# Deeper software pipeline of the conv phase: one more step of lag between quantise, conv, combine and the x1 transposes on ACT, DVE and PE

A Trainium2 kernel in raw Bass, reviewed for correctness before it was run.

## The reference

~~~python
import numpy as np
import jax
import jax.numpy as jnp
def _softmax(x, axis=-1):
    return jax.nn.softmax(x, axis=axis)
def _gelu(x):
    return jax.nn.gelu(x, approximate=True)
def _silu(x):
    return jax.nn.silu(x)
def _sigmoid(x):
    return jax.nn.sigmoid(x)
def _layernorm(x, axis=-1, eps=1e-5):
    m = jnp.mean(x, axis=axis, keepdims=True)
    v = jnp.var(x, axis=axis, keepdims=True)
    return (x - m) / jnp.sqrt(v + eps)
def _scatter_add(tgt, idx, src, axis=0):
    return tgt.at[idx].add(src)
def _segment_sum(src, seg, n):
    return jax.ops.segment_sum(src, seg, n)
kernel_name = 'mk_conv_preact_d2_conv_nchw32_e1a23c'
def setup_inputs(seed: int = 0):
    np.random.seed(seed)
    _w = jnp.asarray
    def _rec_inputs():
        import jax
        import jax.numpy as jnp
        _gk = jax.random.key(seed)
        x = -7.109e-05 + 0.9999 * jax.random.normal(jax.random.fold_in(_gk, 1), (8, 32, 512, 512), jnp.float32)
        return x
    x = _rec_inputs()
    def _L0_conv_setup():
        import jax, jax.numpy as jnp
        import numpy as np
        from jax import lax
        MAXV = 127.0
        def _quantize_per_tensor(t):
            s = jnp.max(jnp.abs(t))
            q = jnp.clip(jnp.round(t * (MAXV / s)), -MAXV, MAXV)
            return (q, s)
        key = jax.random.key(seed)
        k1, k2, k3 = jax.random.split(key, 3)
        x = jax.random.normal(k1, (8, 32, 512, 512), dtype=jnp.float32)
        weight = jax.random.normal(k2, (32, 32, 3, 3), dtype=jnp.float32) * 0.06
        bias = jax.random.normal(k3, (32,), dtype=jnp.float32) * 0.05
        return {'x': x, 'weight': weight, 'bias': bias}
    _L0_conv_all = _L0_conv_setup()
    _L0_conv_in = {k: v for k, v in _L0_conv_all.items() if k in ('weight', 'bias', )}
    del _L0_conv_all
    def _L1_conv_setup():
        import jax, jax.numpy as jnp
        import numpy as np
        B, DV, NX, NY = (8, 32, 256, 256)
        KX, KY = (16, 16)
        key = jax.random.key(seed)
        k1, k2, k3 = jax.random.split(key, 3)
        x = jax.random.normal(k1, (B, DV, NX, NY), dtype=jnp.float32)
        R_real = jax.random.uniform(k2, (DV, DV, 2 * KX, KY), dtype=jnp.float32)
        R_imag = jax.random.uniform(k3, (DV, DV, 2 * KX, KY), dtype=jnp.float32)
        return {'x': x, 'R_real': R_real, 'R_imag': R_imag}
    _L1_conv_all = _L1_conv_setup()
    _L1_conv_in = {k: v for k, v in _L1_conv_all.items() if k in ('R_real', 'R_imag', )}
    del _L1_conv_all
    return {
        "x": x,
        "L0_conv_weight": _L0_conv_in["weight"],
        "L0_conv_bias": _L0_conv_in["bias"],
        "L1_conv_R_real": _L1_conv_in["R_real"],
        "L1_conv_R_imag": _L1_conv_in["R_imag"],
    }
def reference(x, L0_conv_weight, L0_conv_bias, L1_conv_R_real, L1_conv_R_imag):
    import jax
    import jax.numpy as jnp
    def _L0_conv_ref(x, weight, bias):
        import jax, jax.numpy as jnp
        import numpy as np
        from jax import lax
        MAXV = 127.0
        def _quantize_per_tensor(t):
            s = jnp.max(jnp.abs(t))
            q = jnp.clip(jnp.round(t * (MAXV / s)), -MAXV, MAXV)
            return (q, s)
        qx, sx = _quantize_per_tensor(x)
        qw, sw = _quantize_per_tensor(weight)
        out = lax.conv_general_dilated(qx, qw, window_strides=(1, 1), padding=((1, 1), (1, 1)), dimension_numbers=('NCHW', 'OIHW', 'NCHW'))
        out = out * (sx * sw / (MAXV * MAXV))
        return out + bias.reshape(1, -1, 1, 1)
    def _L1_conv_ref(x, R_real, R_imag):
        import jax, jax.numpy as jnp
        import numpy as np
        B, DV, NX, NY = (8, 32, 256, 256)
        KX, KY = (16, 16)
        nX, nY = (x.shape[-2], x.shape[-1])
        kX = R_real.shape[2] // 2
        kY = R_real.shape[3]
        xf = jnp.fft.rfft2(x, norm='ortho')
        ix = jnp.concatenate([jnp.arange(kX), nX - kX + jnp.arange(kX)])
        xc = xf[:, :, ix, :kY]
        R = jax.lax.complex(R_real, R_imag)
        y = jnp.einsum('ijab,ejab->eiab', R, xc)
        out_f = jnp.zeros_like(xf).at[:, :, ix, :kY].set(y)
        return jnp.fft.irfft2(out_f, s=(nX, nY), norm='ortho')
    def _gn(v, G=16, eps=1e-5):
        B_, C_, H_, W_ = v.shape
        g = v.reshape(B_, G, C_ // G, H_, W_)
        m = jnp.mean(g, axis=(2, 3, 4), keepdims=True)
        s = jnp.var(g, axis=(2, 3, 4), keepdims=True)
        return ((g - m) / jnp.sqrt(s + eps)).reshape(v.shape)
    def _ln_c(v, eps=1e-6):
        m = jnp.mean(v, axis=1, keepdims=True)
        s = jnp.var(v, axis=1, keepdims=True)
        return (v - m) / jnp.sqrt(s + eps)
    def _ln_t(v, eps=1e-5):
        m = jnp.mean(v, axis=-1, keepdims=True)
        s = jnp.var(v, axis=-1, keepdims=True)
        return (v - m) / jnp.sqrt(s + eps)
    def _to_tokens(v):
        B_, C_, H_, W_ = v.shape
        return v.reshape(B_, C_, H_ * W_).transpose(0, 2, 1)
    def _from_tokens(t, like):
        B_, C_, H_, W_ = like.shape
        return t.transpose(0, 2, 1).reshape(B_, C_, H_, W_)
    x = x + _L0_conv_ref(_gn(x), L0_conv_weight, L0_conv_bias)
    x = x + _L1_conv_ref(_gn(x), L1_conv_R_real, L1_conv_R_imag)
    return x
_drawn_inputs = setup_inputs
def setup_inputs(seed=0):
    import zlib
    import numpy as np
    out = dict(_drawn_inputs(seed))
    spreads = {}
    factors = {}
    for name, (base, spread) in spreads.items():
        noise = np.random.default_rng([zlib.crc32(name.encode()), seed]).standard_normal(out[name].shape)
        drawn = base * np.exp(spread * noise) if base else spread * noise
        out[name] = jnp.asarray(drawn.astype(out[name].dtype))
    for name, factor in factors.items():
        out[name] = (out[name] * factor).astype(out[name].dtype)
    return out
~~~

## The kernel before

This version passed the check below.

Parts that the change does not touch are left out, as marked.

~~~python
import numpy as np
import concourse.bass as bass
from concourse import mybir
from contextlib import ExitStack
F32 = mybir.dt.float32
BF16 = mybir.dt.bfloat16
ALU = mybir.AluOpType
ACT = mybir.ActivationFunctionType
AXX = mybir.AxisListType.X
ds = bass.ds
C = 32
HW = 512
GC = 2
NG = C // GC
KM = 16
NJ = 4
MAGIC = 12582912.0
QMAX = 127.0
EPS = 1e-5
WP = HW + 4
NS = KM + 1
NK = 2 * NS
def build(nc, x, wt, bias, rt, eh, ew, gj, ei, ident, mean, gsel, bsel, comb, gsum, gbc, pavg, out):
    B = x.shape[0]
    NT = B * NG
    GT = B * C
    FT = GC * HW * HW // 128
    NCH = HW // 16
    T = B * NCH
    SL = 8
    TB = NCH
    HF = 2 * HW
    FC = NJ * HW
    x1 = nc.dram_tensor("x1_scratch", [B, C, HW, HW], F32, kind="Internal").ap()
# ... lines 35 to 40 left out
    with ctx:
        def sb(name, shape, dt=F32):
            return ctx.enter_context(nc.sbuf_tensor(name, shape, dt))
        def sem(name):
            return ctx.enter_context(nc.semaphore(name))
# ... lines 46 to 66 left out
        stat = sb("stat", [128, 4 * NT])
        ssq = sb("ssq", [128, 2 * TB])
        wst = sb("wst", [128, 2 * 3 * C])
        wq = sb("wq", [128, 2 * 3 * C], BF16)
# ... lines 71 to 80 left out
        ps = [ctx.enter_context(nc.psum_tensor(f"ps{k}", [128, 2048], F32)) for k in range(2)]
# ... lines 82 to 176 left out
        NCONST = 12
        block = ctx.enter_context(nc.Block())
        @block.sync
        def _(sp):
# ... lines 181 to 191 left out
            def load(t):
                b, m = divmod(t, TB)
                for r in range(4):
                    sp.dma_start(xslot(t % SL)[32 * r:32 * r + 32, :].rearrange("p (g w) -> p g w", g=4),
                                 x_rows[b, m, r]).then_inc(s_x_in[t % SL], 16)
            def store(t):
                b, m = divmod(t, TB)
                for r in range(4):
                    sp.dma_start(x1_rows[b, m, r],
# ... lines 201 to 206 left out
            for t in range(T):
                sp.wait_ge(s_ev, 2 * t + 2)
                store(t)
                if t and t + 7 < T:
                    sp.wait_ge(s_x_out[(t - 1) % SL], ((t - 1) // SL + 1) * 64)
                    sp.wait_ge(s_t, 4 * t)
# ... lines 213 to 220 left out
                if k == 4:
                    sp.wait_ge(s_mx, KM)
                sp.dma_start(xslot(k), x1_chan[k]).then_inc(s_e_in[k], 16)
            with sp.Fori(1, GT // SL) as i:
                for k in range(SL):
                    sp.wait_ge(s_e_out[k], i * 16)
                    sp.dma_start(xslot(k), x1_chan[ds(i * SL + k, 1)].rearrange("o p f -> (o p) f")).then_inc(
                        s_e_in[k], 16)
            for k in range(SL):
                sp.wait_ge(s_e_out[k], (GT // SL) * 16)
        @block.gpsimd
        def _(pool):
            nc.gpsimd.memset(wst[:], 0.0).then_inc(s_wst0, 1)
            pool.wait_ge(s_wst0, 1)
            wm = wst[:].rearrange("p (a v m) -> p a v m", a=2, v=3)
            for a in range(2):
                for kh in range(3):
                    pool.dma_start(wm[32 * (kh + a):32 * (kh + a) + 32, a], wt[:, kh]).then_inc(s_wl, 16)
            for r in range(4):
                pool.dma_start(bcol[32 * r:32 * r + 32, :], bias).then_inc(s_wl, 16)
            pool.dma_start(brow[:], bias.rearrange("c o -> o c")).then_inc(s_wl, 16)
        NWL = (6 + 4 + 1) * 16
        def col(k, p=128):
            return sc[0:p, k:k + 1]
        def st(n, c):
            return stat[:, ds(c + n * NT, 1)] if not isinstance(c, int) else stat[:, n * NT + c:n * NT + c + 1]
        @block.scalar
        def _(act):
            def group_sum(k, landed, n):
                act.wait_ge(s_g_in[k], landed)
                act.activation(junk_a, gslot(k), ACT.Identity, accum_out=st(0, n)).then_inc(s_asum, 1)
            def squares(k, n, free):
                act.wait_ge(s_mean, n + 1)
                act.activation(st(1, n), bank(k)[:, 0:1], ACT.Copy).then_inc(s_nmean, 1)
                act.wait_ge(s_nmean, n + 1)
                if free:
                    act.wait_ge(s_max, n - 1)
                act.activation(sqs[:, k % 2], gslot(k), ACT.Square, bias=st(1, n),
                               accum_out=st(2, n)).then_inc(s_sq, 1)
            for k in range(4):
                if k % 2 == 0:
                    group_sum(k, 16, k)
                if k:
                    squares(k - 1, k - 1, k - 1 >= 2)
            with act.Fori(1, NT // 4) as i:
                for k in range(4):
                    if k % 2 == 0:
                        group_sum(k, i * 16 + 16, i * 4 + k)
                    squares((k - 1) % 4, i * 4 + (k - 1), True)
            squares(3, NT - 1, True)
            act.wait_ge(s_f1d, 1)
            act.activation(sc[0:NT, 7:9], sc[0:NT, 5:7], ACT.Sqrt).then_inc(s_f1a, 1)
            def scaled(t):
                b = t // TB
                act.wait_ge(s_x_in[t % SL], (t // SL + 1) * 64)
                if t >= 2:
                    act.wait_ge(s_r, t - 1)
                act.activation(u[:, t % 2, 0:HF], xslot(t % SL)[:, 0:HF], ACT.Identity,
                               bias=qtab[:, 2 * B + b:2 * B + b + 1],
                               scale=qtab[:, B + b:B + b + 1]).then_inc(s_ua, 1)
            def turned(t, v):
                act.wait_ge(s_t, 4 * t + v + 1)
                if t >= 2 and v == 0:
                    act.wait_ge(s_w, t - 1)
                act.activation(xt[:, t % 2, v], bank(4 + v % 2), ACT.Copy).then_inc(s_te, 1)
            def squared(t):
                b, m = divmod(t, TB)
                act.wait_ge(s_ev, 2 * t + 2)
                if t >= 2 * TB and m == 0:
                    act.wait_ge(s_dc, b - 1)
                act.activation(junk_q, xslot(t % SL), ACT.Square, bias=qtab[:, 3 * B + b:3 * B + b + 1],
                               accum_out=ssq[:, (b % 2) * TB + m:(b % 2) * TB + m + 1]).then_inc(s_ss, 1)
            def w_copied(t):
                b, m = divmod(t, TB)
                act.wait_ge(s_w, t + 1)
                if b and m == 3:
                    act.wait_ge(s_vt, 8 * b)
                act.activation(vbuf[:, (m - 3) * 128:(m + 1) * 128], bank(6), ACT.Copy).then_inc(s_ve, 1)
            def h_copied(b):
                act.wait_ge(s_hs, b + 1)
                if b:
                    act.wait_ge(s_x2, b)
                act.activation(dbuf[:], bank(7), ACT.Copy).then_inc(s_dd, 1)
            def root(b):
                act.wait_ge(s_vr, b + 1)
                act.activation(col(7), col(5), ACT.Sqrt).then_inc(s_rt, 1)
            act.wait_ge(s_qt, 1)
            for i in range(T + 14):
                e = i - (TB + 4)
                if i < T:
                    scaled(i)
                if 5 <= i and i - 5 < T and (i - 5) % 4 == 3:
                    w_copied(i - 5)
                if e >= 5 and (e - 5) % TB == 0:
                    h_copied((e - 5) // TB)
                if 3 <= i and i - 3 < T:
                    turned(i - 3, 0)
                    turned(i - 3, 1)
                    squared(i - 3)
                    turned(i - 3, 2)
                    turned(i - 3, 3)
                if e >= 8 and (e - 8) % TB == 0:
                    root((e - 8) // TB)
            def mixed_copy(n):
                act.wait_ge(s_mx, n + 1)
                if n >= 2:
                    act.wait_ge(s_mt, n - 1)
                act.activation(ymixv(n, 1, 0, 0), mixv(n, 1, 0), ACT.Copy)
                act.activation(ymixv(n, 1, 0, 1), mixv(n, 1, 1), ACT.Copy)
                act.activation(ymixv(n, 1, 1, 0), mixv(n, 1, 1), ACT.Copy)
                act.activation(ymixv(n, 1, 1, 1), mixv(n, 1, 0), ACT.Copy, scale=-1.0).then_inc(s_mea, 1)
            def turned_copy(n):
                act.wait_ge(s_mt, n + 1)
                act.activation(tmixv(n, 1, 0), turnv(n, 1, 0), ACT.Copy)
                act.activation(tmixv(n, 1, 1), turnv(n, 1, 1), ACT.Copy).then_inc(s_mta, 1)
            for n in range(KM):
                mixed_copy(n)
                if n:
                    turned_copy(n - 1)
            turned_copy(KM - 1)
            def z_weights(k, t):
                for o in (0, 64):
                    last = act.activation(yz[0:2 * KM, 128 * (k % 2) + o:128 * (k % 2) + o + 64],
                                          tmix[:, ds(t * 64, 64)], ACT.Copy)
                last.then_inc(s_tz, 1)
            def z_first(k, t):
                act.wait_ge(s_z, t + 1)
                act.activation(z12[:, k % 2], bank(4 + k % 2), ACT.Copy).then_inc(s_z1, 1)
                act.wait_ge(s_z1, t + 1)
                act.activation(z13[0:64, k % 2], z12[0:64, k % 2], ACT.Copy).then_inc(s_z1c, 1)
            def e_store(k, t):
                act.wait_ge(s_add, t * 2 + 2)
                act.dma_start(out_chan[ds(t, 1)].rearrange("o p f -> (o p) f"), xslot(k)).then_inc(s_e_out[k], 16)
            act.wait_ge(s_mta, KM)
            act.wait_ge(s_bz, 1)
            z_weights(0, 0)
            z_weights(1, 1)
            for k in range(SL):
                z_first(k, k)
                if k >= 2:
                    e_store(k - 2, k - 2)
                z_weights(k, k + 2)
            with act.Fori(1, GT // SL - 1) as i:
                for k in range(SL):
                    z_first(k, i * SL + k)
                    e_store((k - 2) % SL, i * SL + (k - 2))
                    z_weights(k, i * SL + (k + 2))
            for k in range(SL):
                t = GT - SL + k
                z_first(k, t)
                e_store((k - 2) % SL, t - 2)
                if t + 2 < GT:
                    z_weights(k, t + 2)
            e_store(6, GT - 2)
            e_store(7, GT - 1)
        @block.vector
        def _(dve):
            chain = [0]
            def link(ins):
                chain[0] += 1
                ins.then_inc(s_dch, 1)
                dve.wait_ge(s_dch, chain[0])
            link(nc.vector.memset(ones_s[:], 1.0))
            def group_sum(k, landed, n):
                dve.wait_ge(s_g_in[k], landed)
                nc.vector.scalar_tensor_tensor(out=junk_v, in0=gslot(k)[:, 0:FT // 2], scalar=0.0,
                                               in1=gslot(k)[:, FT // 2:FT], op0=ALU.add, op1=ALU.add,
                                               accum_out=st(0, n)).then_inc(s_dsum, 1)
            def largest(k, n):
                dve.wait_ge(s_sq, n + 1)
                nc.vector.tensor_reduce(st(3, n), sqs[:, k % 2], AXX, ALU.max).then_inc(s_max, 1)
            for k in range(4):
                if k % 2:
                    group_sum(k, 16, k)
                if k:
                    largest(k - 1, k - 1)
            with dve.Fori(1, NT // 4) as i:
                for k in range(4):
                    if k % 2:
                        group_sum(k, i * 16 + 16, i * 4 + k)
                    largest((k - 1) % 4, i * 4 + (k - 1))
            largest(3, NT - 1)
            def newton(n, w):
                v, r, t, y = (sc[0:n, c:c + w] for c in (5, 7, 9, 11))
                link(nc.vector.reciprocal(t, r))
                link(nc.vector.tensor_tensor(y, v, t, ALU.mult))
                link(nc.vector.tensor_tensor(y, y, r, ALU.add))
                link(nc.vector.tensor_scalar(y, y, 0.5, None, ALU.mult))
                link(nc.vector.reciprocal(col(13, n), col(11, n)))
            dve.wait_ge(s_f1p, 1)
# ... lines 411 to 414 left out
            link(nc.vector.tensor_reduce(col(3, NT), mxs, AXX, ALU.max))
            nc.vector.tensor_scalar(col(6, NT), col(3, NT), 1.0e-34, None, ALU.max).then_inc(s_f1d, 1)
            dve.wait_ge(s_f1a, 1)
            newton(NT, 2)
            nc.vector.tensor_tensor(col(15, NT), col(12, NT), col(13, NT), ALU.mult).then_inc(s_f1d, 1)
            dve.wait_ge(s_wl, NWL)
            nc.vector.tensor_reduce(col(16), wst[:], AXX, ALU.max, apply_absolute_value=True).then_inc(s_f1d, 1)
            dve.wait_ge(s_f1p, 2)
            link(nc.vector.tensor_reduce(col(17, 1), bank(1, 1)[:, 0:NT], AXX, ALU.max))
            link(nc.vector.tensor_reduce(col(18, 1), bank(1, 1)[:, 128:256], AXX, ALU.max))
            link(nc.vector.reciprocal(sc[0:1, 20:22], sc[0:1, 17:19]))
            link(nc.vector.tensor_scalar(sc[0:1, 20:22], sc[0:1, 20:22], QMAX, None, ALU.mult))
            link(nc.vector.tensor_tensor(col(22, 1), col(17, 1), col(18, 1), ALU.mult))
            nc.vector.tensor_scalar(col(22, 1), col(22, 1), 1.0 / (QMAX * QMAX), None, ALU.mult).then_inc(s_f1d, 1)
            dve.wait_ge(s_f1p, 3)
            link(nc.vector.tensor_copy(sc[:, 24:27], bank(2)[:, 0:3]))
            link(nc.vector.tensor_tensor(col(27, NT), col(13, NT), col(24, NT), ALU.mult))
            nc.vector.tensor_scalar(rhs_t[:, 0:B], bsel_s[:], col(1, NT), None, ALU.mult)
            nc.vector.tensor_scalar(rhs_t[:, B:2 * B], bsel_s[:], col(27, NT), None, ALU.mult).then_inc(s_f1d, 1)
            link(nc.vector.tensor_scalar(wst[:], wst[:], col(25), None, ALU.mult))
            link(nc.vector.tensor_scalar(wq[:], wst[:], MAGIC, MAGIC, ALU.add, ALU.subtract))
            link(nc.vector.memset(btab[:], 0.0))
            nc.vector.tensor_scalar(btab[0:32, 0:1], bcol[0:32, :], float(HW), None, ALU.mult)
            nc.vector.tensor_scalar(btab[32:64, 1:2], bcol[32:64, :], float(HW), None, ALU.mult)
            link(nc.vector.tensor_scalar(brow[:], brow[:], float(HW), None, ALU.mult))
            dve.wait_ge(s_f1p, 4)
            link(nc.vector.tensor_copy(qtab[:, 0:2 * B], bank(3)[:, 0:2 * B]))
            link(nc.vector.tensor_tensor(qtab[:, 2 * B:3 * B], qtab[:, 0:B], qtab[:, B:2 * B], ALU.mult))
            link(nc.vector.tensor_scalar(qtab[:, 3 * B:4 * B], qtab[:, 0:B], bcol[:, 0:1], None, ALU.add))
            dve.wait_ge(s_const, 16 * NCONST)
            link(nc.vector.tensor_copy(gj_s[:], gj_stage))
            dve.wait_ge(s_sq, NT)
            link(nc.vector.memset(q[:], 0.0))
            link(nc.vector.memset(qs[:], 0.0))
            nc.vector.memset(qedge[:], 0.0).then_inc(s_qt, 1)
            dve.wait_ge(s_qt, 1)
            def quantise(t):
                b, m = divmod(t, TB)
                g0 = 4 * (t % 4)
                dve.wait_ge(s_x_in[t % SL], (t // SL + 1) * 64)
                nc.vector.tensor_scalar(u[:, t % 2, HF:2 * HF], xslot(t % SL)[:, HF:2 * HF], qtab[:, b:b + 1],
                                        qtab[:, B + b:B + b + 1], ALU.add, ALU.mult).then_inc(s_u, 1)
                dve.wait_ge(s_u, t + 1)
                dve.wait_ge(s_ua, t + 1)
                nc.vector.tensor_scalar(q[:, g0:g0 + 4, 2:2 + HW], u[:, t % 2].rearrange("p (g w) -> p g w", g=4),
                                        MAGIC, MAGIC, ALU.add, ALU.subtract).then_inc(s_r, 1)
                dve.wait_ge(s_r, t + 1)
                nc.vector.tensor_copy(qs[0:64, g0:g0 + 4, :], q[64:128, g0:g0 + 4, :])
                if m == 0:
                    nc.vector.memset(qs[64:128, 15, :], 0.0)
                    nc.vector.tensor_copy(qedge[64:128, :], q[0:64, 0, :])
                elif g0 == 0:
                    nc.vector.tensor_copy(qs[64:128, 15, :], q[0:64, 0, :])
                if g0 == 0:
                    nc.vector.tensor_copy(qs[64:128, 0:3, :], q[0:64, 1:4, :]).then_inc(s_q, 1)
                else:
                    nc.vector.tensor_copy(qs[64:128, g0 - 1:g0 + 3, :], q[0:64, g0:g0 + 4, :]).then_inc(s_q, 1)
            def combine(t, h):
                dve.wait_ge(s_conv, 2 * t + h + 1)
                half = xslot(t % SL)[:, h * HF:(h + 1) * HF]
                nc.vector.scalar_tensor_tensor(out=half, in0=ps[0][:, h * HF:(h + 1) * HF], scalar=col(26), in1=half,
                                               op0=ALU.mult, op1=ALU.add).then_inc(s_ev, 1)
            def rows_copied(b, n):
                dve.wait_ge(s_vt, 8 * b + n + 1)
                nc.vector.tensor_copy(vt[:, :, 4 * n:4 * n + 4, :],
                                      bank(7).rearrange("p (c g k) -> p g c k", c=4, g=8)).then_inc(s_vte, 1)
            def sums(b):
                dve.wait_ge(s_x0, b + 1)
                dve.wait_ge(s_ss, (b + 1) * TB)
                nc.vector.tensor_reduce(ssum[:], ssq[:, (b % 2) * TB:(b % 2) * TB + TB], AXX, ALU.add)
                nc.vector.tensor_tensor(dc[:], bank(7)[:, 0:2], btab[:], ALU.add).then_inc(s_dc, 1)
            def variance(b):
                dve.wait_ge(s_st, b + 1)
                link(nc.vector.tensor_copy(st4[:], bank(7)[:, 0:4]))
                link(nc.vector.tensor_tensor(col(31), st4[:, 1:2], qtab[:, b:b + 1], ALU.add))
                link(nc.vector.tensor_tensor(col(32), col(31), col(31), ALU.mult))
                link(nc.vector.tensor_scalar(col(33), st4[:, 0:1], 1.0 / (GC * HW * HW), EPS, ALU.mult, ALU.add))
                nc.vector.tensor_tensor(col(5), col(33), col(32), ALU.subtract).then_inc(s_vr, 1)
            def spectrum(b):
                dve.wait_ge(s_rt, b + 1)
                newton(128, 1)
                link(nc.vector.tensor_tensor(dc[0:64, :], dc[0:64, :], st4[0:64, 2:4], ALU.subtract))
                dve.wait_ge(s_x2, b + 1)
                link(nc.vector.tensor_scalar(x2o[:, b], bank(7).rearrange("p (y k v) -> p y k v", y=KM, k=KM), col(13),
                                             None, ALU.mult))
                nc.vector.tensor_scalar(x2o[0:64, b, 0, 0, :], dc[0:64, :], col(13, 64), None,
                                        ALU.mult).then_inc(s_x2e, 1)
            for i in range(T + 14):
                e = i - (TB + 4)
                b, j = divmod(e, TB)
                small = e >= 0
                if i < T:
                    quantise(i)
                if i == T:
                    nc.vector.memset(qs[64:128, 15, :], 0.0).then_inc(s_q, 1)
                if small and 1 <= j < 5:
                    rows_copied(b, 2 * j - 1)
                if 2 <= i and i - 2 < T:
                    combine(i - 2, 0)
                    combine(i - 2, 1)
                if small and j < 4:
                    rows_copied(b, 2 * j)
                if small and j == 6:
                    sums(b)
                if small and j == 7:
                    variance(b)
                if small and j == 9:
                    spectrum(b)
            def mixed_copy(n):
                dve.wait_ge(s_mx, n + 1)
                if n >= 2:
                    dve.wait_ge(s_mt, n - 1)
                nc.vector.tensor_copy(ymixv(n, 0, 0, 0), mixv(n, 0, 0))
                nc.vector.tensor_copy(ymixv(n, 0, 0, 1), mixv(n, 0, 1))
                nc.vector.tensor_copy(ymixv(n, 0, 1, 0), mixv(n, 0, 1))
                nc.vector.tensor_scalar(ymixv(n, 0, 1, 1), mixv(n, 0, 0), -1.0, None, ALU.mult).then_inc(s_mev, 1)
            def turned_copy(n):
                dve.wait_ge(s_mt, n + 1)
                nc.vector.tensor_copy(tmixv(n, 0, 0), turnv(n, 0, 0))
                nc.vector.tensor_copy(tmixv(n, 0, 1), turnv(n, 0, 1)).then_inc(s_mtv, 1)
            for n in range(KM):
                mixed_copy(n)
                if n:
                    turned_copy(n - 1)
            turned_copy(KM - 1)
            dve.wait_ge(s_mta, KM)
            dve.wait_ge(s_mtv, KM)
            zdc = tmix.rearrange("p (b c x) -> p x b c", b=B, c=C)[0:1, 0]
            nc.vector.tensor_tensor(zdc, zdc, brow[:].rearrange("p (o c) -> p o c", o=1).broadcast_to([1, B, C]),
                                    ALU.add).then_inc(s_bz, 1)
            def z_rest(k, t):
                dve.wait_ge(s_z1, t + 1)
                nc.vector.tensor_tensor(z23[64:128, k % 2], bank(4 + k % 2)[64:128, :], z12[64:128, k % 2],
                                        ALU.subtract).then_inc(s_z23, 1)
                dve.wait_ge(s_z23, t + 1)
                nc.vector.tensor_copy(z12[64:128, k % 2], z23[64:128, k % 2]).then_inc(s_z2, 1)
                dve.wait_ge(s_z2, t + 1)
                nc.vector.tensor_tensor(z13[64:128, k % 2], z23[64:128, k % 2], z12[64:128, k % 2],
                                        ALU.subtract).then_inc(s_z3, 1)
            def add(k, landed, t):
                dve.wait_ge(s_e_in[k], landed)
                for hj in range(2):
                    dve.wait_ge(s_o, t * 2 + (hj + 1))
                    half = xslot(k)[:, hj * 2 * HW:(hj + 1) * 2 * HW]
                    nc.vector.tensor_tensor(half, ps[0][:, hj * 2 * HW:(hj + 1) * 2 * HW], half,
                                            ALU.add).then_inc(s_add, 1)
            for k in range(SL):
                z_rest(k, k)
                if k:
                    add(k - 1, 16, k - 1)
            with dve.Fori(1, GT // SL) as i:
                for k in range(SL):
                    z_rest(k, i * SL + k)
                    add((k - 1) % SL, i * 16 + (16 if k else 0), i * SL + (k - 1))
            add(SL - 1, GT // SL * 16, GT - 1)
        @block.tensor
        def _(pe):
            mm = nc.tensor.matmul
            pe.wait_ge(s_const, 16 * NCONST)
            with pe.Fori(0, NT // 4) as i:
                for k in range(4):
                    pe.wait_ge(s_dsum if k % 2 else s_asum, i * 2 + (k // 2 + 1))
                    mm(bank(k)[:, 0:1], mean_s[:], st(0, i * 4 + k), start=True, stop=True).then_inc(s_mean, 1)
            pe.wait_ge(s_sq, NT)
            pe.wait_ge(s_max, NT)
            for n in range(3):
                last = nc.tensor.transpose(bank(0, NT)[:, 128 * n:128 * n + 128],
                                           stat[:, (n + 1) * NT:(n + 2) * NT], id_s[:])
            last.then_inc(s_f1p, 1)
            pe.wait_ge(s_f1d, 3)
            nc.tensor.transpose(bank(1, 1)[:, 0:NT], col(15, NT), id_s[0:NT, 0:NT])
            nc.tensor.transpose(bank(1, 1)[:, 128:256], col(16), id_s[:]).then_inc(s_f1p, 1)
            pe.wait_ge(s_f1d, 4)
            mm(bank(2)[:, 0:3], ones_s[:], sc[0:1, 20:23], start=True, stop=True).then_inc(s_f1p, 1)
            pe.wait_ge(s_f1d, 5)
            mm(bank(3)[:, 0:2 * B], gsel_s[:], rhs_t[:], start=True, stop=True).then_inc(s_f1p, 1)
            def conv(t, h):
                if h == 0:
                    pe.wait_ge(s_q, t + 2)
                if t:
                    pe.wait_ge(s_ev, 2 * (t - 1) + h + 1)
                for g in (2 * h, 2 * h + 1):
                    n = 4 * (t % 4) + g
                    above = qs[:, n - 1] if n else (qs[:, 15] if t % TB else qedge)
                    for dw in range(3):
                        for cg, a, src in ((1, 0, q[:, n]), (2, 1, q[:, n]), (3, 0, qs[:, n]), (0, 1, above)):
                            last = mm(ps[0][32 * cg:32 * cg + 32, HW * g:HW * g + HW],
                                      wq[:, (3 * a + dw) * C:(3 * a + dw + 1) * C], src[:, 1 + dw:1 + dw + HW],
                                      start=(dw == 0), stop=(dw == 2))
                last.then_inc(s_conv, 1)
            def turn_x1(t, v):
                if v == 0:
                    pe.wait_ge(s_ev, 2 * t + 2)
                if 4 * t + v >= 2:
                    pe.wait_ge(s_te, 4 * t + v - 1)
                for g in range(4):
                    last = nc.tensor.transpose(bank(4 + v % 2)[:, 128 * g:128 * g + 128],
                                               xslot(t % SL)[:, g * HW + 128 * v:g * HW + 128 * v + 128], id_s[:])
                last.then_inc(s_t, 1)
            def along_w1(t):
                pe.wait_ge(s_te, 4 * t + 4)
                if t >= 4 and t % 4 == 0:
                    pe.wait_ge(s_ve, t // 4)
                for v in range(4):
                    for g in range(4):
                        last = mm(ps[1][32 * g:32 * g + 32, 1024 + 128 * (t % 4):1024 + 128 * (t % 4) + 128],
                                  ew_s[:, 32 * v:32 * v + 32], xt[:, t % 2, v, 128 * g:128 * g + 128],
                                  start=(v == 0), stop=(v == 3))
                last.then_inc(s_w, 1)
            def turn_rows(b, n):
                if n == 0:
                    pe.wait_ge(s_ve, (b + 1) * TB // 4)
                    if b:
                        pe.wait_ge(s_x2e, b)
                else:
                    pe.wait_ge(s_vte, 8 * b + n)
                for c in range(4):
                    last = nc.tensor.transpose(bank(7)[:, 128 * c:128 * c + 128], vrows[:, 4 * n + c], id_s[:])
                last.then_inc(s_vt, 1)
            def along_h1(b):
                pe.wait_ge(s_vte, 8 * b + 8)
                for g in range(4):
                    for cs in range(2):
                        last = mm(bank(7)[64 * cs:64 * cs + 64, :], eh_s[:, 64 * g:64 * g + 64],
                                  mixb[:, (2 * g + cs) * HW:(2 * g + cs + 1) * HW], start=(g == 0), stop=(g == 3))
                last.then_inc(s_hs, 1)
            def combos(y0, y1):
                for y in range(y0, y1):
                    for g in range(4):
                        last = mm(bank(7)[32 * g:32 * g + 32, 32 * y:32 * y + 32], dky[:, y],
                                  comb_s[:, 32 * g:32 * g + 32], start=True, stop=True)
                return last
            def dc_first(b):
                pe.wait_ge(s_dd, b + 1)
                combos(0, 1).then_inc(s_x0, 1)
            def spread(b):
                pe.wait_ge(s_dc, b + 1)
                mm(bank(7)[:, 0:1], gsum_s[:], ssum[:], start=True, stop=True)
                mm(bank(7)[:, 1:2], gbc_s[:], dc[:, 0:1], start=True, stop=True)
                mm(bank(7)[:, 2:4], pavg_s[:], dc[:], start=True, stop=True).then_inc(s_st, 1)
            def spectra(b):
                pe.wait_ge(s_vr, b + 1)
                combos(0, KM).then_inc(s_x2, 1)
            for i in range(T + 14):
                e = i - (TB + 4)
                b, j = divmod(e, TB)
                small = e >= 0
                if 1 <= i <= T:
                    conv(i - 1, 0)
                if 3 <= i and i - 3 < T:
                    turn_x1(i - 3, 0)
                    turn_x1(i - 3, 1)
                if small and j < 4:
                    turn_rows(b, 2 * j)
                if 1 <= i <= T:
                    conv(i - 1, 1)
                if 3 <= i and i - 3 < T:
                    turn_x1(i - 3, 2)
                    turn_x1(i - 3, 3)
                if 4 <= i and i - 4 < T:
                    along_w1(i - 4)
                if small and j < 4:
                    turn_rows(b, 2 * j + 1)
                if small and j == 4:
                    along_h1(b)
                if small and j == 6:
                    dc_first(b)
                if small and j == 7:
                    spread(b)
                if small and j == 9:
                    spectra(b)
            def mix(n):
                if n >= 2:
                    pe.wait_ge(s_mev, n - 1)
                    pe.wait_ge(s_mea, n - 1)
                half, k = divmod(2 * n, KM)
                for m in range(2 * KM):
                    md = k * KM + m
                    last = mm(bank(2 * (n % 2) + m // KM, C)[:, m % KM * 2 * B:(m % KM + 1) * 2 * B], r_s[64 * half:64 * half + 64, md, :],
                              x2v[64 * half:64 * half + 64, md, :], start=True, stop=True)
                last.then_inc(s_mx, 1)
            def turn_mixed(n):
                pe.wait_ge(s_mev, n + 1)
                pe.wait_ge(s_mea, n + 1)
                if n >= 2:
                    pe.wait_ge(s_mtv, n - 1)
                    pe.wait_ge(s_mta, n - 1)
                for kk in range(2):
                    for o in range(2):
                        for b in range(B):
                            last = nc.tensor.transpose(turnv(n, kk, o)[:, b * C:(b + 1) * C],
                                                       ymix_v[:, n % 2, kk, o, b].rearrange("p r y -> p (r y)"),
                                                       id_s[0:C, 0:C])
                last.then_inc(s_mt, 1)
            pe.wait_ge(s_rl, 16)
            pe.wait_ge(s_x2e, B)
            for n in range(KM):
                mix(n)
                if n:
                    turn_mixed(n - 1)
            turn_mixed(KM - 1)
            def along_w(k, n):
                pe.wait_ge(s_tz, n + 1)
                if not isinstance(n, int) or n >= 2:
                    pe.wait_ge(s_z23, n - 1)
                mm(bank(4 + k % 2), yz[0:2 * KM, 128 * (k % 2):128 * (k % 2) + 128], ei_s[:],
                   start=True, stop=True).then_inc(s_z, 1)
            def inverse(k, n):
                pe.wait_ge(s_z1c, n + 1)
                pe.wait_ge(s_z3, n + 1)
                for hj in range(2):
                    if not isinstance(n, int) or n >= 1:
                        pe.wait_ge(s_add, n * 2 + (hj - 1))
                    for j in (2 * hj, 2 * hj + 1):
                        for v in range(3):
                            last = mm(bank(j), gj_s[:, (j * 3 + v) * 128:(j * 3 + v + 1) * 128],
                                      (z12, z12, z13)[v][:, k % 2], start=(v == 0), stop=(v == 2))
                    last.then_inc(s_o, 1)
            for k in range(SL):
                along_w(k, k)
                if k:
                    inverse(k - 1, k - 1)
            with pe.Fori(1, GT // SL) as i:
                for k in range(SL):
                    along_w(k, i * SL + k)
                    inverse((k - 1) % SL, i * SL + (k - 1))
            inverse(SL - 1, GT - 1)
def bf16_parts(a, n):
    rest, parts = np.asarray(a, np.float32).astype(np.float64), []
    for _ in range(n):
        m, e = np.frexp(rest)
        parts.append(np.ldexp(np.rint(m * 256), e - 8))
        rest = rest - parts[-1]
    return parts
def constants(B):
    f = np.float64
    th = 2 * np.pi / HW
    p, j, w = np.arange(128), np.arange(NJ), np.arange(HW)
    h = NJ * p[:, None] + j[None, :]
    k = np.arange(NS)
    hr = 16 * (p // 4)[:, None] + 4 * j[None, :] + (p % 4)[:, None]
    eh = np.zeros((128, NJ, 64))
    eh[:, :, :NK] = np.concatenate([np.cos(th * hr[..., None] * k), np.sin(th * hr[..., None] * k)], -1)
    eh = eh.reshape(128, NJ * 64)
    ky = np.arange(KM)
    a = th * w.reshape(4, 128).T[..., None] * ky
    ew = (np.concatenate([np.cos(a), np.sin(a)], -1) / HW).reshape(128, 4 * 2 * KM)
    kx = np.concatenate([np.arange(KM), -np.arange(1, KM + 1)])
# ... lines 763 to 786 left out
def kernel(x, L0_conv_weight, L0_conv_bias, L1_conv_R_real, L1_conv_R_imag):
# ... lines 788 to 790 left out
    B = x.shape[0]
    R = np.stack([np.asarray(L1_conv_R_real), np.asarray(L1_conv_R_imag)])
    R = np.stack([R[:, :, :, :KM], R[:, :, :, :KM - 1:-1]])
    R = R.transpose(0, 1, 3, 4, 5, 2).reshape(128, KM * KM * C)
# ... lines 795 to 797 left out
    for name, a in arrays.items():
        feed[f"in_{name}"] = np.ascontiguousarray(a)
        aps[name] = nc.dram_tensor(f"in_{name}", list(a.shape), F32, kind="ExternalInput").ap()
    out = nc.dram_tensor("out", list(x.shape), F32, kind="ExternalOutput").ap()
# ... lines 802 to 805 left out
~~~

## The change

The fused conv and forward-transform loop gets one more stage of slack. ACT scales tile `i + 1` while DVE quantises tile `i`. PE convolves tile `i - 2`, DVE combines tile `i - 3`, and PE and ACT turn tile `i - 4`. PE also issues each pair of transposes ahead of a conv half, so that it has ready work while conv waits for PSUM to be evacuated. The per-batch small steps move by one with the rest, and the loops run `T + 15` steps so that the last batch still reaches its spectrum.

~~~diff
--- before.py
+++ after.py
@@ -304,24 +304,26 @@
             def root(b):
                 act.wait_ge(s_vr, b + 1)
                 act.activation(col(7), col(5), ACT.Sqrt).then_inc(s_rt, 1)
             act.wait_ge(s_qt, 1)
-            for i in range(T + 14):
-                e = i - (TB + 4)
-                if i < T:
-                    scaled(i)
-                if 5 <= i and i - 5 < T and (i - 5) % 4 == 3:
-                    w_copied(i - 5)
-                if e >= 5 and (e - 5) % TB == 0:
-                    h_copied((e - 5) // TB)
-                if 3 <= i and i - 3 < T:
-                    turned(i - 3, 0)
-                    turned(i - 3, 1)
-                    squared(i - 3)
-                    turned(i - 3, 2)
-                    turned(i - 3, 3)
-                if e >= 8 and (e - 8) % TB == 0:
-                    root((e - 8) // TB)
+            scaled(0)
+            for i in range(T + 15):
+                b, j = divmod(i - (TB + 5), TB)
+                small = i >= TB + 5
+                if i + 1 < T:
+                    scaled(i + 1)
+                if 6 <= i and i - 6 < T and (i - 6) % 4 == 3:
+                    w_copied(i - 6)
+                if small and j == 5:
+                    h_copied(b)
+                if 4 <= i and i - 4 < T:
+                    turned(i - 4, 0)
+                    turned(i - 4, 1)
+                    squared(i - 4)
+                    turned(i - 4, 2)
+                    turned(i - 4, 3)
+                if small and j == 8:
+                    root(b)
             def mixed_copy(n):
                 act.wait_ge(s_mx, n + 1)
                 if n >= 2:
                     act.wait_ge(s_mt, n - 1)
@@ -498,21 +500,20 @@
                 link(nc.vector.tensor_scalar(x2o[:, b], bank(7).rearrange("p (y k v) -> p y k v", y=KM, k=KM), col(13),
                                              None, ALU.mult))
                 nc.vector.tensor_scalar(x2o[0:64, b, 0, 0, :], dc[0:64, :], col(13, 64), None,
                                         ALU.mult).then_inc(s_x2e, 1)
-            for i in range(T + 14):
-                e = i - (TB + 4)
-                b, j = divmod(e, TB)
-                small = e >= 0
+            for i in range(T + 15):
+                b, j = divmod(i - (TB + 5), TB)
+                small = i >= TB + 5
                 if i < T:
                     quantise(i)
                 if i == T:
                     nc.vector.memset(qs[64:128, 15, :], 0.0).then_inc(s_q, 1)
                 if small and 1 <= j < 5:
                     rows_copied(b, 2 * j - 1)
-                if 2 <= i and i - 2 < T:
-                    combine(i - 2, 0)
-                    combine(i - 2, 1)
+                if 3 <= i and i - 3 < T:
+                    combine(i - 3, 0)
+                    combine(i - 3, 1)
                 if small and j < 4:
                     rows_copied(b, 2 * j)
                 if small and j == 6:
                     sums(b)
@@ -654,26 +655,25 @@
                 mm(bank(7)[:, 2:4], pavg_s[:], dc[:], start=True, stop=True).then_inc(s_st, 1)
             def spectra(b):
                 pe.wait_ge(s_vr, b + 1)
                 combos(0, KM).then_inc(s_x2, 1)
-            for i in range(T + 14):
-                e = i - (TB + 4)
-                b, j = divmod(e, TB)
-                small = e >= 0
-                if 1 <= i <= T:
-                    conv(i - 1, 0)
-                if 3 <= i and i - 3 < T:
-                    turn_x1(i - 3, 0)
-                    turn_x1(i - 3, 1)
+            for i in range(T + 15):
+                b, j = divmod(i - (TB + 5), TB)
+                small = i >= TB + 5
+                if 4 <= i and i - 4 < T:
+                    turn_x1(i - 4, 0)
+                    turn_x1(i - 4, 1)
+                if 2 <= i and i - 2 < T:
+                    conv(i - 2, 0)
                 if small and j < 4:
                     turn_rows(b, 2 * j)
-                if 1 <= i <= T:
-                    conv(i - 1, 1)
-                if 3 <= i and i - 3 < T:
-                    turn_x1(i - 3, 2)
-                    turn_x1(i - 3, 3)
                 if 4 <= i and i - 4 < T:
-                    along_w1(i - 4)
+                    turn_x1(i - 4, 2)
+                    turn_x1(i - 4, 3)
+                if 2 <= i and i - 2 < T:
+                    conv(i - 2, 1)
+                if 5 <= i and i - 5 < T:
+                    along_w1(i - 5)
                 if small and j < 4:
                     turn_rows(b, 2 * j + 1)
                 if small and j == 4:
                     along_h1(b)
~~~

## The check

The check is the build for the chip, then a run in the instruction-level simulator with its race detector on. The run must end, and the outputs must be finite and agree with the reference within bounds. The ways it can end:

A. it passes
B. a data race: two accesses to the same memory (SBUF, PSUM or DRAM) that nothing orders, a PSUM bank conflict among them
C. a semaphore race: a wait that different increments can meet, or an increment or clear that is not ordered with a wait and can change what the wait sees
D. deadlock or hang: instructions wait on each other for ever, whether the build finds the cycle, the simulator stops, or the run times out
E. NaN or inf turns up in an output or on the way
F. wrong values: finite, but they differ from the reference by more than the check allows
G. a read of memory that was never written or still holds another tile's data, or an access out of bounds
H. the build refuses the kernel: no space, an operand or instruction that the hardware rules do not allow, or a check of the builder such as low-precision accumulation
I. the chip stops the program with an error

## The review, before the run

Numbers used: B = 8, TB = 32, T = 256, SL = 8. The arrays `q` and `qs` are rings of 16 groups (`g0 = 4 * (t % 4)`), so they hold four tiles.

**q/qs ring (highest risk).** DVE writes it in `quantise`, PE reads it in `conv`. The forward direction is explicit: `pe.wait_ge(s_q, t + 2)`. The reverse direction has no wait of its own. `quantise(i)` relies on DVE having already run a `combine`, whose `dve.wait_ge(s_conv, 2 * t + h + 1)` proves that a conv has finished.

- Before: step i-1 ended with `combine(i - 3)`, so conv(i-3) was finished before `quantise(i)`.
- After: step i-1 ends with `combine(i - 4)`, so only conv(i-4) is known to be finished.

The body of slot `i % 4` belongs to tile i-4, so `q` itself is safe. However, conv(i-3) also reads one group of that slot: `above = qs[:, n - 1] if n else (qs[:, 15] if t % TB else qedge)`. With n = 4*((i-3)%4), that is group 4*(i%4)+3 over all 128 partitions. `quantise(i)` overwrites it with `nc.vector.tensor_copy(qs[0:64, g0:g0 + 4, :], q[64:128, g0:g0 + 4, :])`.

First case, i = 4: `quantise(4)` writes `qs[0:64, 0:4]`, and conv(1, 0) reads `qs[:, 3]` for n = 4. Partitions 32:64 of that group hold the row above, which has nonzero weights.

Other paths that could order the two do not reach far enough:

- `s_ua >= i + 1` comes from `scaled(i)`, in ACT step i-1. It follows `turned(i - 6, 3)`, which proves PE only as far as turn_x1(i-6, 3) in PE step i-2, just past conv(i-4, 0). conv(i-3, 0) is in PE step i-1.
- `s_x_in` for tile i rests on SP's loop at t = i-7, which is far behind.
- `s_r` and `s_u` are DVE's own.
- `rows_copied` in step i-1 would prove conv(i-3, 0) through `s_vt`, but only in a few steps per batch and never at i = 4.

The timing is also close. conv(i-3, 0) may start only after `combine(i-4, 0)`. DVE then needs just `combine(i-4, 1)` and two `tensor_scalar` ops before the overwriting copy. PE meanwhile has twelve N=512 matmuls for its first group. The Trainium skill's "Trainium Architecture — The Big Picture" page says engines synchronise only through semaphores, and none covers this pair.

**Other ring writes.** `qs[64:128, g0 - 1:g0 + 3]` replaces data last read by conv(i-5) and conv(i-4): safe. The `qs[64:128, 15]` memsets at m == 0 and at i == T need conv(t-4): safe. `qedge` is rewritten every 32 tiles: safe.

**u.** Two deep; `act.wait_ge(s_r, t - 1)` covers `scaled` running one step ahead: safe.

**ps[0].** conv(t, h) waits `s_ev` of combine(t-1, h): safe.

**Banks 4 and 5, xt, bank 6.** `s_t`/`s_te`, `s_w` and `s_ve` use absolute tile counts. Turned, along_w1 and w_copied all move by one together: safe.

**xslot.** Eight slots; SP waits for `s_x_out` and `s_t`, which are absolute counts, before reuse. The part of SP that is not shown is unchanged.

**Deadlock.** PE step i needs combine(i-4), quantise(i-1) and combine(i-3). The last needs quantise(i), scaled(i) from ACT step i-1 and conv(i-3) from PE step i-1. turn_x1(i-4, 2) needs turned(i-4, 0), behind scaled(i+1), which needs quantise(i-1). turn_rows(b, 0) at step 32b+37 needs w_copied(32b+31), at the same ACT step and ahead of its turns. No cycle.

**Counts.** The last small index is 270 - 37 = 233 = 7*32 + 9, so `spectrum(7)` and `spectra(7)` run. `s_q` reaches T + 1 for conv(T-1). Shapes, dtypes and arithmetic are unchanged.

Least trusted place: the copy into `qs[0:64, g0:g0 + 4, :]` against conv's `above` read. A five-tile ring, or a wait on `s_conv >= 2 * (t - 3) + 1` before that copy, would close it.

Chances: A 4%, B 90%, C 1%, D 1%, E 0.5%, F 2.5%, G 0.5%, H 0.3%, I 0.2%.

Forecast: B.

## The result

The version failed with a data race.

~~~text
RaceCondition: Single-core race (core 0)
WRITE(area) without proper synchronization with prior op READ(area) which is PE instruction #187, but this WRITE is only synchronized with PE instructions through #183.
Prior Instruction I-11834 :  PE Matmult out=[dt.float32@ps0_set:[[2048, 32], [1, 512]]] in=[dt.bfloat16@area_set+9805:[[34944, 128], [1, 512]], dt.bfloat16@wq_set+96:[[192, 128], [1, 32]]] start_tensor_calc=True stop_tensor_calc=False tile_size=(128, 32) tile_position=(0, 0) 
Current Instruction I-7843 : DVE TensorCopy wait:S[rounded_done]>=5 out=[dt.bfloat16@area_set+8256:[[34944, 64], [1, 2064]]] in=[dt.bfloat16@area_set+2236416:[[34944, 64], [1, 2064]]] 
~~~

## The repair

A later version passed the same check. Against the failing version:

~~~diff
--- before.py
+++ after.py
@@ -498,27 +498,27 @@
                 link(nc.vector.tensor_tensor(dc[0:64, :], dc[0:64, :], st4[0:64, 2:4], ALU.subtract))
                 dve.wait_ge(s_x2, b + 1)
                 link(nc.vector.tensor_scalar(x2o[:, b], bank(7).rearrange("p (y k v) -> p y k v", y=KM, k=KM), col(13),
                                              None, ALU.mult))
                 nc.vector.tensor_scalar(x2o[0:64, b, 0, 0, :], dc[0:64, :], col(13, 64), None,
                                         ALU.mult).then_inc(s_x2e, 1)
             for i in range(T + 15):
                 b, j = divmod(i - (TB + 5), TB)
                 small = i >= TB + 5
+                if 3 <= i and i - 3 < T:
+                    combine(i - 3, 0)
+                    combine(i - 3, 1)
+                if small and 1 <= j < 5:
+                    rows_copied(b, 2 * j - 1)
                 if i < T:
                     quantise(i)
                 if i == T:
                     nc.vector.memset(qs[64:128, 15, :], 0.0).then_inc(s_q, 1)
-                if small and 1 <= j < 5:
-                    rows_copied(b, 2 * j - 1)
-                if 3 <= i and i - 3 < T:
-                    combine(i - 3, 0)
-                    combine(i - 3, 1)
                 if small and j < 4:
                     rows_copied(b, 2 * j)
                 if small and j == 6:
                     sums(b)
                 if small and j == 7:
                     variance(b)
                 if small and j == 9:
                     spectrum(b)
             def mixed_copy(n):
~~~

## Which parts matter

Each of these was run through the same check:

- only the part of the repair at lines 507 to 507 (from `if i < T:`) of the failing version: failed with a data race ("PsumBankConflict: PSUM bank conflict (core 0): DVE READ(ps0) and the earlier PE WRITE(ps0) both use PSUM bank 0, partitions 0-31, and nothing orders them: the earlier instruction is PE instruction #195 and engine DVE is only synchronized with PE instructions through #183. Two engines may not access one 2048-byte PSUM bank within the same 32-partition quadrant at the same time, reads included and whether or not their bytes overlap (here partitions 0-31 on PE and 0-127 on DVE): the bank is one single-ported RAM per partition and the hardware does not arbit")
- only the part of the repair at lines 511 to 515 (from `if small and 1 <= j < 5:`) of the failing version: failed with a data race, as before

## Why

The tool names exactly one pair of instructions.

**The write.** It is a DVE `TensorCopy` with `S[rounded_done]>=5`. In `quantise`, `dve.wait_ge(s_r, t + 1)` gives t = 4. The source starts at 2236416 = 64 * 34944, which is partition 64, offset 0. The destination starts at 8256 = 16 * 516, just past `q`, on 64 partitions and 2064 = 4 * 516 elements. That is `nc.vector.tensor_copy(qs[0:64, g0:g0 + 4, :], q[64:128, g0:g0 + 4, :])` with g0 = 0.

**The read.** Its source is at 9805 = 8256 + 3 * 516 + 1, so `qs` group 3 with dw = 0. The weights start at 96, so a = 1. The output is at partition 0 and column 0, so cg = 0 and g = 0. This is the `above` operand, `qs[:, n - 1]` with n = 4, which is conv(1, 0).

**The counts.** Before the conv loop PE issues 128 mean matmuls (NT = 128) and 3 + 2 + 1 + 1 transposes and matmuls, 135 in all. conv(0, 0) and conv(0, 1) take 24 each and end at #183. The fourth matmul of conv(1, 0), where cg = 0 is last in the tuple, is #187.

**Why nothing orders them.** The ring holds four tiles, but a conv reads one group of the tile before its own. The slot that `quantise(i)` refills is therefore read last by conv(i-3, 0), except where tile i-3 is the first of a batch and `qedge` is read instead. DVE learns that a conv is done from `dve.wait_ge(s_conv, 2 * t + h + 1)` in `combine`.

The old loop ended step i-1 with combine(i-3). The changed loop ends it with `combine(i - 3, 1)` evaluated at i-1, which is combine(i-4). At i = 4 that is combine(0, 1), which proves PE through #183. The ring was not deepened to match the extra lag.

**The repair.** The move of `combine(i - 3, 0)` and `combine(i - 3, 1)` ahead of `quantise(i)` is the cure. DVE now waits for `s_conv >= 2 * (i - 3) + 2` before it refills the slot, so conv(i-3) is complete. This is a real ordering through a semaphore. It also restores the old DVE order: combine(i-3), quantise(i), combine(i-2), quantise(i+1). The extra lag between those two calls is given up.

**The part runs.** The insertion and the deletion are two halves of one move, and each half alone fails.

- The insertion alone runs every combine twice and increments `s_ev` twice. The first combine(0, 0) releases conv(1, 0), and the second one reads ps0 bank 0 again. PE #195 is #183 + 12, the last g = 0 matmul of conv(1, 0). That conflict is made by the half edit.
- The deletion alone removes `combine`, and with it the wait on `s_conv`. It failed with a data race, but its message is not printed.

`rows_copied(b, 2 * j - 1)` moved in the same two parts, so no run separates it. By the code, the reported pair needs only the move of `combine`.

**What is not settled.** No run shows whether the ACT or PE part of the change matters. By the code, the order of convs on PE is unchanged and only DVE's proof of them slipped. The tool reports one pair. That most later trips have the same gap follows from the code.

## On a chip

Yes, it can: the Trainium skill's overview page, "Trainium Architecture — The Big Picture", says that engines run in parallel, synchronise only through semaphores, and that unsynchronised access to the same memory is a real hazard. If the copy lands before the matmul reads, partitions 32:64 of the group give conv(1, 0) a row of tile 4 in place of the row above, with nonzero weights. Whether the timing on a chip loses that race is not shown.

## The review in hindsight

The review was right in letter and in place. The deciding step was to ask what tells DVE that the slot's last reader is done, and to list every reader, the `above` line included. It separated "The body of slot `i % 4` belongs to tile i-4, so `q` itself is safe" from the one group that conv(i-3, 0) still reads, and worked the case i = 4. The tool named that very copy and that very read.

It also tried the other paths (`s_ua`, `s_x_in`, `rows_copied`) and found that none reaches conv(i-3, 0) at i = 4; `rows_copied` does so in a few steps per batch. The tool's "only synchronized with PE instructions through #183" agrees.

Its two suggested cures, a five-tile ring or a wait on `s_conv >= 2 * (t - 3) + 1`, are not run. The version that passed moved `combine` instead, and the review did not mention that choice, which needs neither memory nor a new wait.

## What to carry to other kernels

When a pipeline stage is moved one step later, recompute for every ring which wait proves that the last reader is done; that wait may belong to the very stage that moved. Count halo reads as readers: a consumer that also reads the previous tile's edge keeps the slot one tile longer. Then consider deepening the ring with the lag, or placing the wait that frees the slot before the refill, and recompute the last reader again. A move tested only as its insertion or only as its deletion can fail for a new reason, as the run with the insertion alone did here.
